# A change to a kernel

A Trainium2 kernel in Tile for eight cores. Each change is traced through the code before it is run; then its result is given, and at the end why.

## The inputs

From the reference program:

~~~python
kernel_name = 'mk_sandwich_d1_jaxref_r4_7a4c79'
_drawn_inputs = setup_float32
def setup_float32(seed: int=0):
    np.random.seed(seed)
    _w = jnp.asarray
    def _L0_attn_setup():
        import jax, jax.numpy as jnp
        import numpy as np
        B, N, D = (8, 256, 256)
        H = 16
        HD = D // H
        key = jax.random.key(0)
        ks = jax.random.split(key, 5)
        s = 0.02
        return {'x': jax.random.normal(ks[0], (B, N, D), dtype=jnp.float32), 'w_attn': jax.random.normal(ks[1], (D, 3 * D), dtype=jnp.float32) * s, 'b_attn': jnp.zeros((3 * D,), dtype=jnp.float32), 'w_proj': jax.random.normal(ks[2], (D, D), dtype=jnp.float32) * s, 'b_proj': jnp.zeros((D,), dtype=jnp.float32)}
    _L0_attn_in = _L0_attn_setup()
    def _L0_ffn_setup():
        import jax, jax.numpy as jnp
        import numpy as np
        D_IN, D_HID = (256, 1024)
        def _ternary(key, shape):
            return jax.random.randint(key, shape, -1, 2).astype(jnp.float32)
        def _tlin(x, w, s):
            return jnp.einsum('bsi,oi->bso', x, w) * s
        key = jax.random.key(0)
        ks = jax.random.split(key, 12)
        inv = lambda fan: 1.0 / np.sqrt(fan).astype(np.float32)
        return {'x': jax.random.normal(ks[0], (4, 512, D_IN), dtype=jnp.float32), 'w1_w': _ternary(ks[1], (D_HID, D_IN)), 'w1_s': jax.random.uniform(ks[2], (D_HID,), dtype=jnp.float32) * inv(D_IN), 'w2_w': _ternary(ks[3], (D_HID, D_IN)), 'w2_s': jax.random.uniform(ks[4], (D_HID,), dtype=jnp.float32) * inv(D_IN), 'h1_w': _ternary(ks[5], (D_HID, D_HID)), 'h1_s': jax.random.uniform(ks[6], (D_HID,), dtype=jnp.float32) * inv(D_HID), 'h2_w': _ternary(ks[7], (D_HID, D_HID)), 'h2_s': jax.random.uniform(ks[8], (D_HID,), dtype=jnp.float32) * inv(D_HID), 'w3_w': _ternary(ks[9], (D_IN, D_HID)), 'w3_s': jax.random.uniform(ks[10], (D_IN,), dtype=jnp.float32) * inv(D_HID)}
    _L0_ffn_in = _L0_ffn_setup()
    _d = {'L0_attn_x': _L0_attn_in['x'], 'L0_attn_w_attn': _L0_attn_in['w_attn'], 'L0_attn_b_attn': _L0_attn_in['b_attn'], 'L0_attn_w_proj': _L0_attn_in['w_proj'], 'L0_attn_b_proj': _L0_attn_in['b_proj'], 'L0_ffn_w1_w': _L0_ffn_in['w1_w'], 'L0_ffn_w1_s': _L0_ffn_in['w1_s'], 'L0_ffn_w2_w': _L0_ffn_in['w2_w'], 'L0_ffn_w2_s': _L0_ffn_in['w2_s'], 'L0_ffn_h1_w': _L0_ffn_in['h1_w'], 'L0_ffn_h1_s': _L0_ffn_in['h1_s'], 'L0_ffn_h2_w': _L0_ffn_in['h2_w'], 'L0_ffn_h2_s': _L0_ffn_in['h2_s'], 'L0_ffn_w3_w': _L0_ffn_in['w3_w'], 'L0_ffn_w3_s': _L0_ffn_in['w3_s']}
    _x0 = _d['L0_attn_x']
    _d['L0_attn_x'] = jax.random.normal(jax.random.fold_in(jax.random.key(0), 1), (1, 4096, 256), dtype=_x0.dtype)
    del _x0
    return _d
def setup_float32(seed=0):
    import zlib
    import numpy as np
    out = dict(_drawn_inputs(seed))
    spreads = {'L0_attn_b_attn': (0.0, 0.1), 'L0_attn_b_proj': (0.0, 0.1)}
    factors = {}
    for name, (base, spread) in spreads.items():
        noise = np.random.default_rng([zlib.crc32(name.encode()), seed]).standard_normal(out[name].shape)
        drawn = base * np.exp(spread * noise) if base else spread * noise
        out[name] = jnp.asarray(drawn.astype(out[name].dtype))
    for name, factor in factors.items():
        out[name] = (out[name] * factor).astype(out[name].dtype)
    return out
def setup_inputs():
    return {k: jnp.asarray(v).astype(jnp.bfloat16) for k, v in setup_float32(0).items()}
~~~

## The kernel

This version passes the check below.

~~~python
import numpy as np
import ml_dtypes
from contextlib import ExitStack
import concourse.bass as bass
from concourse import mybir
BF = mybir.dt.bfloat16
F32 = mybir.dt.float32
ACT = mybir.ActivationFunctionType
ALU = mybir.AluOpType
ENG = mybir.EngineType
CORES = ("core_a", "core_b", "hbm")
GROUPS = [list(range(8))]
D = 256
EPS = 1e-5
CHUNKS = [(0, 256), (256, 384), (384, 512)]
BUDGET = 2048
SAFE_SCORE = 60.0
SAFE_ROW = (SAFE_SCORE * 4.0 / 257.0) ** 2 / 16.0
END = "end"
HOLD = "hold"
LOCK = "lock"
def input_shard_spec():
    return {
        "L0_ffn_w1_w": (CORES, None),
        "L0_ffn_w2_w": (CORES, None),
        "L0_ffn_h1_w": (CORES, None),
        "L0_ffn_h2_w": (CORES, None),
        "L0_ffn_w3_w": (None, CORES),
        "L0_ffn_w1_s": (CORES,),
        "L0_ffn_w2_s": (CORES,),
        "L0_ffn_h1_s": (CORES,),
        "L0_ffn_h2_s": (CORES,),
    }
def _masks():
    k = np.arange(128)[:, None]
    jj = np.arange(16)[None, :]
    return np.stack([(k <= 8 * jj + r) for r in range(8)]).astype(ml_dtypes.bfloat16)
def _slack():
    return (8 * np.arange(128)[:, None] + 7 - np.arange(1032)[None, :]).astype(np.float32)
def _stream():
    out, cur, fill = [], [], 0
    for ci, (c0, c1) in enumerate(CHUNKS):
        d0, d1 = c0 // 16, c1 // 16
        kbs = [0] + list(range(max(d0, 1), d1)) + list(range(1, d0))
        for Q in range(4):
            for kb in kbs:
                lo = max(c0, 16 * kb)
                if kb == 0 and cur and fill + c1 - c0 > 512:
                    out.append((cur, fill))
                    cur, fill = [], 0
                while lo < c1:
                    n = min(c1 - lo, 512 - fill)
                    cur.append((ci, Q, kb, lo, n, fill, kb == 0 and lo == c0, kb == kbs[-1], kb == kbs[-1] and lo + n == c1))
                    fill += n
                    lo += n
                    if fill == 512:
                        out.append((cur, fill))
                        cur, fill = [], 0
    if cur:
        out.append((cur, fill))
    return out
def kernel(tc, ins, outs):
    nc = tc.nc
    x = ins["L0_attn_x"]
    out = outs[0]
    pid = nc.sync.partition_id()
    iddram = nc.inline_tensor(np.eye(128).astype(ml_dtypes.bfloat16), name="kident")
    mdram = nc.inline_tensor(_masks(), name="kmasks")
    bdram = nc.inline_tensor(np.kron(np.eye(8), np.ones((16, 16))).astype(ml_dtypes.bfloat16), name="kblk")
    fdram = nc.inline_tensor(_slack(), name="kslack")
    with ExitStack() as es:
        P1 = es.enter_context(tc.tile_pool(name="persist", bufs=1))
        PW = es.enter_context(tc.tile_pool(name="work", bufs=3))
        PP = es.enter_context(tc.tile_pool(name="probs", bufs=6))
        OP = es.enter_context(tc.tile_pool(name="psO", bufs=1, space=bass.MemoryType.PSUM))
        MP = es.enter_context(tc.tile_pool(name="psM", bufs=1, space=bass.MemoryType.PSUM))
        eS = ExitStack()
        SP = eS.enter_context(tc.tile_pool(name="psS", bufs=3, space=bass.MemoryType.PSUM))
        e0 = ExitStack()
        P0 = e0.enter_context(tc.tile_pool(name="early", bufs=1))
        def st(nm="s"):
            return SP.tile([128, 2, 512], F32, tag="s", name=nm)
        def mt(nm):
            return MP.tile([128, 512], F32, tag="m", name=nm)[:]
        def ot():
            return OP.tile([128, 512], F32, tag="po", name="po")
        xkv = P0.tile([128, 4, D], BF, name="xkv")
        nc.sync.dma_start(out=xkv[:], in_=x[0].rearrange("(c t p) d -> c p t d", c=8, p=128)[bass.ds(pid, 1)].rearrange("o p t d -> (o p) t d"))
        xq = P1.tile([128, 4, D], BF, name="xq")
        nc.sync.dma_start(out=xq[:], in_=x[0].rearrange("(t p r) d -> r p t d", r=8, p=128)[bass.ds(pid, 1)].rearrange("o p t d -> (o p) t d"))
        dmask = P1.tile([128, 16], BF, name="dmask")
        nc.sync.dma_start(out=dmask[:], in_=mdram[bass.ds(pid, 1)].rearrange("o p f -> (o p) f"))
        wa = P0.tile([128, 2, 768], BF, name="wa")
        nc.scalar.dma_start(out=wa[:], in_=ins["L0_attn_w_attn"][:, :].rearrange("(c p) f -> p c f", p=128))
        ba = P0.tile([1, 768], BF, name="ba")
        nc.scalar.dma_start(out=ba[:], in_=ins["L0_attn_b_attn"][:].unsqueeze(0))
        ident = P1.tile([128, 128], BF, name="ident")
        nc.scalar.dma_start(out=ident[:], in_=iddram[:, :])
        blk = P0.tile([128, 128], BF, name="blk")
        nc.scalar.dma_start(out=blk[:], in_=bdram[:, :])
        wraw = P0.tile([128, 2816], BF, name="wraw")
        nc.sync.dma_start(out=wraw[:, 0:256], in_=ins["L0_ffn_w1_w"][:, :])
        nc.sync.dma_start(out=wraw[:, 256:512], in_=ins["L0_ffn_w2_w"][:, :])
        nc.sync.dma_start(out=wraw[:, 512:1536], in_=ins["L0_ffn_h1_w"][:, :])
        nc.sync.dma_start(out=wraw[:, 1536:2560], in_=ins["L0_ffn_h2_w"][:, :])
        nc.sync.dma_start(out=wraw[:, 2560:2816].rearrange("p (a i) -> p a i", a=2), in_=ins["L0_ffn_w3_w"][:, :].rearrange("(a p) i -> p a i", p=128))
        wp = P1.tile([128, 4, D], BF, name="wp")
        scol = P0.tile([128, 6], BF, name="scol")
        scf = P0.tile([128, 6], F32, name="scf")
        diag = P0.tile([128, 6, 128], BF, name="diag")
        vaug = [P1.tile([128, 32, 8, 32], BF, name=f"vaug{o}") for o in range(2)]
        qT = P1.tile([128, 4, 512], BF, name="qT")
        kown = P0.tile([128, 4, 512], BF, name="kown")
        vown = P0.tile([128, 2, 4, 128], BF, name="vown")
        wown = P0.tile([128, 2816], BF, name="wown")
        kall = P1.tile([128, 4, 8, 512], BF, name="kall")
        vall = [P0.tile([128, 8, 512], BF, name=f"vall{o}") for o in range(2)]
        wall = P1.tile([128, 8, 2816], BF, name="wall")
        two_ones = float(np.array([0x3F803F80], np.uint32).view(np.float32)[0])
        ALL = slice(0, 128)
        def ln_stats(src_list, parts=None):
            n = len(src_list)
            parts = parts or [ALL] * n
            r = parts[0] if n == 1 else ALL
            st6 = PW.tile([128, n, 6], F32, tag="st6", name="st6")
            mv = PW.tile([128, n, 2], F32, tag="mv", name="mv")
            if any(p != r for p in parts):
                nc.vector.memset(mv[:], 1.0)
            for i, s in enumerate(src_list):
                nc.vector.bn_stats(st6[parts[i], i, :], s)
            for i, s in enumerate(src_list):
                nc.vector.bn_aggr(mv[parts[i], i, :], st6[parts[i], i, :])
            ve = PW.tile([128, n], F32, tag="ve", name="ve")
            nc.vector.tensor_scalar(ve[r], mv[r, :, 1], EPS, None, ALU.add)
            rs = PW.tile([128, n], F32, tag="rs", name="rs")
            nc.gpsimd.tensor_tensor(rs[r], ve[r], mhalf[r, 0:n], op=ALU.pow)
            return mv, rs
        def normalize(dst, src, mv, rs, t, eng=None, r=ALL):
            (eng or nc.vector).tensor_scalar(dst, src, mv[r, t, 0:1], rs[r, t:t + 1], ALU.subtract, ALU.mult)
        mhalf = P1.tile([128, 8], F32, name="mhalf")
        mxq = P1.tile([128, 2], F32, name="mxq")
        ones = P1.tile([1, 128], BF, name="ones")
        warm = P1.tile([128, 128], BF, name="warm")
        wqk = P0.tile([128, 2, 2, 16, 32], BF, name="wqk")
        brow = P0.tile([1, 2, 16, 32], BF, name="brow")
        bcol = P0.tile([128, 2, 4], F32, name="bcol")
        onec = P0.tile([128, 1], BF, name="onec")
        bq4 = P0.tile([128, 4], F32, name="bq4")
        flag = P0.tile([1, 1], mybir.dt.int32, name="flag")
        xT = {}
        def spin(n, late=False):
            if n == 0:
                return
            pw = ot()[:] if late else mt("spin")
            for _ in range(n):
                nc.tensor.matmul(pw[:, 0:128], lhsT=warm[:], rhs=warm[:], start=True, stop=True)
        xnt = {}
        def norm(nm, src, mv, rs):
            xnt[nm] = []
            for t in range(4):
                xn = PW.tile([128, D], BF, tag="xn", name="xn", bufs=4)
                normalize(xn[:], src[:, t, :], mv, rs, t)
                xnt[nm].append(xn)
        def trans(nm, h, eng):
            if h == 0:
                xT[nm] = P0.tile([128, 2, 512], BF, name="xT_" + nm)
            ps = st()
            pt = ps[:].rearrange("p a b -> p (a b)").bitcast(BF)
            for i in range(2):
                for c in range(2):
                    nc.tensor.transpose(pt[:, 256 * i + 128 * c:256 * i + 128 * c + 128], xnt[nm][2 * h + i][:, 128 * c:128 * c + 128], ident[:])
            o_ = xT[nm][:, :, 256 * h:256 * h + 256].rearrange("p c (i f) -> p i c f", i=2)
            i_ = pt[:, 0:512].rearrange("p (i c f) -> p i c f", i=2, c=2)
            if eng == "s":
                nc.scalar.copy(o_, i_)
            else:
                nc.vector.tensor_copy(o_, i_)
        def qk(which, nm, Q, dst, eng):
            ps = st()
            for h in range(2):
                for c in range(2):
                    nc.tensor.matmul(ps[:, 0, 256 * h:256 * h + 256], lhsT=wqk[:, which, c, 4 * Q:4 * Q + 4, :].rearrange("p h d -> p (h d)"), rhs=xT[nm][:, c, 256 * h:256 * h + 256], start=(c == 0), stop=(c == 1))
            b = bcol[:, which, Q:Q + 1]
            if which == 0 and eng == "v":
                nc.vector.tensor_scalar(dst, ps[:, 0, :], b, 0.25, ALU.add, ALU.mult)
            elif which == 0:
                nc.scalar.activation(dst, ps[:, 0, :], ACT.Identity, bias=bq4[:, Q:Q + 1], scale=0.25)
            elif eng == "v":
                nc.vector.tensor_scalar(dst, ps[:, 0, :], b, None, ALU.add)
            else:
                nc.scalar.activation(dst, ps[:, 0, :], ACT.Identity, bias=b)
        def vproj(tt):
            ps = st()
            for i in range(2):
                t = 2 * tt + i
                for c in range(2):
                    nc.tensor.matmul(ps[:, i, 0:256], lhsT=xT["kv"][:, c, 128 * t:128 * t + 128], rhs=wa[:, c, 512:768], start=(c == 0), stop=(c == 1))
            (nc.vector.tensor_copy if tt else nc.scalar.copy)(vown[:, :, 2 * tt:2 * tt + 2, :].rearrange("p o t f -> p t o f"), ps[:, :, 0:256].rearrange("p t (o f) -> p t o f", o=2))
        with tc.manual_schedule(engines={ENG.PE, ENG.Activation, ENG.DVE, ENG.Pool}):
            nc.vector.memset(warm[:], 0.0)
            nc.vector.memset(ones[:], 1.0)
            nc.vector.memset(mhalf[:], -0.5)
            nc.vector.memset(onec[:], 1.0)
            nc.vector.memset(brow[:], 0.0)
            nc.vector.memset(brow[:, 1, :, 16:17], 1.0)
            nc.gpsimd.memset(wqk[:], 0.0)
            for o in range(2):
                nc.gpsimd.memset(vaug[o][:].rearrange("p k h d -> p (k h) d")[:, :, 16:32].bitcast(F32), two_ones)
            spin(38)
            nc.scalar.copy(brow[:, :, :, 0:16], ba[:, 0:512].rearrange("p (t h d) -> p t h d", t=2, d=16))
            for c in range(2):
                nc.scalar.copy(wqk[:, :, c, :, 0:16], wa[:, c, 0:512].rearrange("p (t h d) -> p t h d", t=2, d=16))
            pg = ot()[:].rearrange("p (a b) -> p a b", a=2)
            for which in range(2):
                for o in range(2):
                    f0 = 256 * which + 128 * o
                    dst = pg[:, which, 128 * o:128 * o + 128]
                    for c in range(2):
                        nc.tensor.matmul(dst, lhsT=wa[:, c, f0:f0 + 128], rhs=wa[:, c, f0:f0 + 128], start=(c == 0), stop=False)
                    nc.tensor.matmul(dst, lhsT=ba[:, f0:f0 + 128], rhs=ba[:, f0:f0 + 128], start=False, stop=True)
            pb = st()
            for which in range(2):
                for Q in range(4):
                    nc.tensor.matmul(pb[:, 0, 4 * which + Q:4 * which + Q + 1], lhsT=brow[:, which, 4 * Q:4 * Q + 4, :].rearrange("p h d -> p (h d)"), rhs=ones[:, 0:1], start=True, stop=True)
            nc.scalar.copy(bcol[:].rearrange("p w q -> p (w q)"), pb[:, 0, 0:8])
            nc.scalar.mul(bq4[:], pb[:, 0, 0:4], 0.25)
            spin(18)
            mvk, rsk = ln_stats([xkv[:, t, :] for t in range(4)])
            mvq, rsq = ln_stats([xq[:, t, :] for t in range(4)])
            norm("kv", xkv, mvk, rsk)
            trans("kv", 0, "s")
            spin(6)
            trans("kv", 1, "s")
            spin(9)
            norm("q", xq, mvq, rsq)
            qk(1, "kv", 0, kown[:, 0, :], "s")
            gq = P0.tile([128, 256], F32, name="gq")
            nc.vector.tensor_tensor(gq[:].rearrange("p (o f) -> p o f", o=2), pg[:, 0, 0:256].rearrange("p (o f) -> p o f", o=2), blk[:].unsqueeze(1).broadcast_to([128, 2, 128]), op=ALU.mult)
            gg = P0.tile([128, 256], F32, name="gg")
            nc.vector.tensor_tensor(gg[:], gq[:], pg[:, 1, 0:256], op=ALU.mult)
            gr = P0.tile([128, 2], F32, name="gr")
            nc.vector.tensor_reduce(gr[:], gg[:].rearrange("p (o f) -> p o f", o=2), axis=mybir.AxisListType.X, op=ALU.add)
            okf = P0.tile([128, 2], BF, name="okf")
            nc.vector.tensor_scalar(okf[:], gr[:], SAFE_ROW, None, ALU.is_le)
            trans("q", 0, "s")
            vproj(0)
            trans("q", 1, "v")
            vproj(1)
            pf = st()
            for o in range(2):
                nc.tensor.matmul(pf[0:1, 0, 0:1], lhsT=okf[:, o:o + 1], rhs=onec[:], start=(o == 0), stop=(o == 1))
            nc.vector.tensor_copy(flag[:], pf[0:1, 0, 0:1])
            qk(0, "q", 0, qT[:, 0, :], "v")
            qk(1, "kv", 1, kown[:, 1, :], "v")
            qk(0, "q", 1, qT[:, 1, :], "s")
            qk(1, "kv", 2, kown[:, 2, :], "v")
            qk(0, "q", 2, qT[:, 2, :], "s")
            last_t = CHUNKS[-1][0] // 128
            nc.vector.tensor_copy(mxq[:, 0:1], mvq[:, last_t, 0:1])
            nc.vector.tensor_scalar(mxq[:, 1:2], mvq[:, last_t, 1:2], EPS, None, ALU.add)
            nsafe = nc.values_load(flag[0:1, 0:1], min_val=0, max_val=256)
            qk(1, "kv", 3, kown[:, 3, :], "v")
            qk(0, "q", 3, qT[:, 3, :], "s")
        order = [("k", 0), ("v", 0), ("k", 1), ("k", 2), ("v", 1), ("k", 3)]
        with tc.collective(replica_groups=GROUPS, shared_outs=[kall[:]] + [t[:] for t in vall], sems=6) as cc:
            for i, (nm, a) in enumerate(order):
                dst = kall[:, a] if nm == "k" else vall[a][:]
                src = kown[:, a, :] if nm == "k" else vown[:, a, :, :].rearrange("p a f -> p (a f)")
                cc.remote_dma_broadcast_einops(dst, src, remote_sem=cc.sems[i], repeat="R p f -> S p R f")
            for i, (nm, a) in enumerate(order):
                cc.wait_inc(cc.sems[i], 16, acquire=[kall[:, a] if nm == "k" else vall[a][:]])
        with tc.If(nsafe < 256, preferred_fallthrough_block=False):
            slack = wqk[:].rearrange("p a c h d -> p (a c h d)").bitcast(F32)
            pen = wown[:, 0:2048].bitcast(F32)
            sm = xT["kv"][:].rearrange("p c f -> p (c f)").bitcast(F32)
            mneg = xT["q"][:, 0, 0:128]
            mx = PW.tile([128, 8], F32, tag="mx", name="mx", bufs=1)
            mm1 = PW.tile([128, 1], F32, tag="mm1", name="mm1", bufs=1)
            rowm = PW.tile([128, 4], F32, tag="rowm", name="rowm", bufs=1)
            nc.vector.memset(rowm[:], 0.0)
            for p in range(4):
                nc.vector.memset(rowm[32 * p:32 * p + 32, p:p + 1], 1.0)
            qz = [xT["q"][:, 1, 128 * p:128 * p + 128] for p in range(4)]
            tcol = PW.tile([128, 4], F32, tag="tcol", name="tcol", bufs=1)
            nc.sync.dma_start(out=slack, in_=fdram[:, bass.ds(7 - pid, 1024)])
            for t in range(4):
                nc.vector.memset(tcol[:, t:t + 1], 1024.0 * t)
            nc.vector.memset(mneg, 0.0)
            qv = qT[:].rearrange("p q (t f) -> p (q t) f", t=4)
            with tc.For_i(0, 4, 1) as Q:
                with tc.For_i(0, 4, 1) as t:
                    qd = qv[:, bass.ds(4 * Q + t, 1), :].rearrange("p o f -> p (o f)")
                    for p in range(4):
                        nc.vector.tensor_scalar(qz[p], qd, rowm[:, p:p + 1], None, ALU.mult)
                    for g in range(4):
                        nc.vector.tensor_scalar(pen, slack, tcol[:, bass.ds(t, 1)], -1024.0 * g, ALU.add, ALU.add)
                        nc.vector.tensor_scalar(pen, pen, 0.0, 1e30, ALU.min, ALU.mult)
                        for p in range(4):
                            ps = st()
                            for i in range(2):
                                nc.tensor.matmul(ps[:, i, :], lhsT=qz[p], rhs=kall[:, bass.ds(Q, 1), 2 * g + i, :].rearrange("p o f -> p (o f)"), start=True, stop=True)
                            for i in range(2):
                                nc.vector.tensor_tensor(sm, ps[:, i, :], pen[:, 512 * i:512 * i + 512], op=ALU.add)
                                nc.vector.tensor_reduce(mx[:, 4 + i:5 + i], sm, axis=mybir.AxisListType.X, op=ALU.max)
                            if g == 0:
                                nc.vector.tensor_tensor(mx[:, p:p + 1], mx[:, 4:5], mx[:, 5:6], op=ALU.max)
                            else:
                                nc.vector.tensor_tensor(mx[:, 6:7], mx[:, 4:5], mx[:, 5:6], op=ALU.max)
                                nc.vector.tensor_tensor(mx[:, p:p + 1], mx[:, p:p + 1], mx[:, 6:7], op=ALU.max)
                    for p in range(4):
                        nc.vector.tensor_scalar(mneg[:, 32 * p + 16:32 * p + 17], mx[:, p:p + 1], -1.0, None, ALU.mult)
                    ps = st()
                    pt = ps[:].rearrange("p a b -> p (a b)").bitcast(BF)
                    nc.tensor.transpose(pt[:, 0:128], mneg, ident[:])
                    nc.vector.tensor_tensor(qd, qd, pt[:, 0:128], op=ALU.add)
        nc.gpsimd.memset(wp[:], 0.0)
        for p in range(4):
            nc.sync.dma_start(out=wp[32 * p:32 * p + 16, :, :], in_=ins["L0_attn_w_proj"][:, :].rearrange("(q p d) f -> p d q f", p=4, d=16)[p])
        nc.sync.dma_start(out=wp[16:17, 0, :], in_=ins["L0_attn_b_proj"][:].unsqueeze(0))
        bv = P0.tile([128, 4], BF, name="bv")
        nc.gpsimd.memset(bv[:], 0.0)
        for p in range(4):
            nc.sync.dma_start(out=bv[32 * p:32 * p + 16, :], in_=ins["L0_attn_b_attn"][512:768].rearrange("(q p d) -> p d q", p=4, d=16)[p], allow_slow_non_contiguous=True)
        nc.sync.dma_start(out=bv[16:17, 0:1], in_=onec[0:1, 0:1])
        brow2 = brow[:, 0].rearrange("p h d -> p (h d)").rearrange("p (i f) -> p i f", i=2)
        for i, nm in enumerate(["w1_s", "w2_s", "h1_s", "h2_s"]):
            nc.sync.dma_start(out=scol[:, i:i + 1], in_=ins["L0_ffn_" + nm][:].unsqueeze(1), allow_slow_non_contiguous=True)
        nc.sync.dma_start(out=scol[:, 4:6], in_=ins["L0_ffn_w3_s"][:].rearrange("(a p) -> p a", p=128), allow_slow_non_contiguous=True)
        def vcopy(o, r0, r1):
            nc.vector.tensor_copy(vaug[o][:, 4 * r0:4 * r1, :, 0:16], vall[o][:, r0:r1, :].rearrange("p r (t h d) -> p (r t) h d", h=8, d=16))
        def setup():
            nc.vector.tensor_copy(scf[:], scol[:])
            nc.vector.tensor_scalar(scf[:, 1:2], scf[:, 1:2], 0.5, None, ALU.mult)
            for i in range(6):
                nc.vector.tensor_scalar(diag[:, i, :], ident[:], scf[:, i:i + 1], None, ALU.mult)
            kind = [0] * 2 + [1] * 2 + [2] * 8 + [3] * 8 + [4, 5]
            for g in range(0, 22, 4):
                n = min(4, 22 - g)
                pt = mt("wt")
                for i in range(g, g + n):
                    nc.tensor.matmul(pt[:, 128 * (i - g):128 * (i - g) + 128], lhsT=wraw[:, 128 * i:128 * i + 128], rhs=diag[:, kind[i], :], start=True, stop=True)
                nc.vector.tensor_copy(wown[:, 128 * g:128 * g + 128 * n], pt[:, 0:128 * n])
                yield END
            for r in range(0, 4, 2):
                vcopy(1, r, r + 2)
                yield END
            for o in range(2):
                for r in (4, 6):
                    vcopy(o, r, r + 2)
                    yield END
            for c in range(2):
                h = slice(128 * c, 128 * c + 128)
                ps = mt("bp")
                for Q in range(4):
                    nc.tensor.matmul(ps[0:1, 0:128], lhsT=bv[:, Q:Q + 1], rhs=wp[:, Q, h], start=(Q == 0), stop=(Q == 3))
                nc.vector.tensor_copy(brow2[:, 0, h], ps[0:1, 0:128])
                nc.vector.tensor_tensor(brow2[:, 1, h], ps[0:1, 0:128], brow2[:, 0, h], op=ALU.subtract)
                if c == 0:
                    yield END
            for i in range(2):
                nc.sync.dma_start(out=wp[16 + i:17 + i, 0, :], in_=brow2[:, i, :])
        shuf = [16 + (i % 16) for i in range(32)]
        rows = [[(t, slice(max(c0, 128 * t) - 128 * t, min(c1, 128 * t + 128) - 128 * t)) for t in range(c0 // 128, -(-c1 // 128))] for c0, c1 in CHUNKS]
        x1s = [P1.tile([128, len(a), D], F32, name=f"x1_{i}") for i, a in enumerate(rows)]
        aT = [P1.tile([128, 4, c1 - c0], BF, name=f"aT{i}") for i, (c0, c1) in enumerate(CHUNKS)]
        ofins = [P1.tile([128, len(a), D], BF, name=f"ofin{i}") for i, a in enumerate(rows)]
        class Tl:
            pass
        def make_tiles():
            ts = []
            for pieces, w in _stream():
                for pp in range(2):
                    t = Tl()
                    t.pieces, t.w, t.pp = pieces, w, pp
                    ts.append(t)
            return ts
        po_of = {}
        later = []
        def emit_S(t):
            t.s = st()
            for (_, Q, kb, lo, n, off, *_) in t.pieces:
                for i in range(2):
                    p = 2 * t.pp + i
                    nc.tensor.matmul(
                        t.s[:, i, off:off + n],
                        lhsT=kall[32 * p:32 * p + 32, Q, kb // 4, 128 * (kb % 4):128 * (kb % 4) + 128],
                        rhs=qT[32 * p:32 * p + 32, Q, lo:lo + n],
                        start=True, stop=True, tile_position=(32 * p, 0))
        def emit_E(t):
            t.pr = PP.tile([128, 2, 512], BF, tag="pr", name="pr")
            nc.scalar.activation(t.pr[:, :, 0:t.w], t.s[:, :, 0:t.w], ACT.Exp)
            for (_, _, kb, lo, n, off, *_) in t.pieces:
                a, b = max(lo, 16 * kb), min(lo + n, 16 * kb + 16)
                if a < b:
                    v = t.pr[:, :, off + a - lo:off + b - lo]
                    nc.vector.tensor_tensor(v, v, dmask[:, a - 16 * kb:b - 16 * kb].unsqueeze(1).broadcast_to([128, 2, b - a]), op=ALU.mult)
        def finish_heads(ci, Q):
            w = CHUNKS[ci][1] - CHUNKS[ci][0]
            end = ci == len(CHUNKS) - 1 and Q == 3
            po = po_of[ci, Q]
            oc = po
            if not end:
                oc = PW.tile([128, 256], F32, tag="oc", name="oc", bufs=2)
                nc.vector.tensor_copy(oc[:, 0:w], po[:, 0:w])
            rb = PW.tile([128, 256], F32, tag="rb", name="rb", bufs=2)
            nc.vector.stream_shuffle(rb[:, 0:w], oc[:, 0:w], shuf)
            def scale(a, b):
                nc.vector.reciprocal(rb[:, a:b], rb[:, a:b])
                nc.vector.tensor_tensor(aT[ci][:, Q, a:b], oc[:, a:b], rb[:, a:b], op=ALU.mult)
            if end:
                scale(0, w)
            else:
                later.extend(lambda a=a: scale(a, min(a + 128, w)) for a in range(0, w, 128))
        def emit_PV(ta, t, pieces):
            for k, (ci, Q, kb, lo, n, off, first, kend, done_) in enumerate(pieces):
                c0 = CHUNKS[ci][0]
                if first:
                    po_of[ci, Q] = ot()
                for p in range(4):
                    nc.tensor.matmul(
                        po_of[ci, Q][32 * p:32 * p + 32, lo - c0:lo - c0 + n],
                        lhsT=vaug[Q // 2][:, kb, 4 * (Q % 2) + p, :],
                        rhs=(ta, t)[p // 2].pr[:, p % 2, off:off + n],
                        start=first, stop=done_, tile_position=(0, 32 * p))
                if done_:
                    finish_heads(ci, Q)
                    if Q == 3 and ci < len(CHUNKS) - 1:
                        queue.append([ci, ffn(ci, False), 0])
                    return pieces[k + 1:]
            return []
        def ffn(ci, last):
            c0, c1 = CHUNKS[ci]
            w = c1 - c0
            nt = len(rows[ci])
            x1, ofin = x1s[ci], ofins[ci]
            pr = [r for _, r in rows[ci]]
            xqr = [xq[r, t, :] for t, r in rows[ci]]
            cl = [slice(128 * t + r.start - c0, 128 * t + r.stop - c0) for t, r in rows[ci]]
            def bank(nm):
                return tb(nm, last) if last or tail else mt(nm)
            def mm(dst, lhsT, rhs, k, n, pos=None):
                nc.tensor.matmul(dst, lhsT=lhsT, rhs=rhs, start=(k == 0), stop=(k == n - 1), **({"tile_position": (0, pos)} if pos is not None else {}))
            def rowmm(dst, t, lhsT, rhs, k, n):
                mm(dst[pr[t], 256 * t:256 * t + 256], lhsT, rhs, k, n, None if pr[t] == ALL else pr[t].start)
            def copy_rows(dst, src, eng):
                full = [t for t in range(nt) if pr[t] == ALL]
                if full:
                    eng(dst[:, 0:len(full), :], src[:, 0:256 * len(full)].rearrange("p (t f) -> p t f", t=len(full)))
                for t in range(nt):
                    if pr[t] != ALL:
                        eng(dst[pr[t], t, :], src[pr[t], 256 * t:256 * t + 256])
            ysb = None if last else PL.tile([128, nt, D], F32, tag=f"z{ci}", name="ysb", bufs=1)
            if not last:
                for _ in range(nt + 1):
                    yield -2
            if not last:
                yield LOCK
            py = bank("py")
            for t in range(nt):
                for Q in range(4):
                    if last and Q == 3:
                        yield -4
                    yield 256
                    rowmm(py, t, aT[ci][:, Q, cl[t]], wp[:, Q, :], Q, 4)
            if last:
                ysb = py[:, 0:256 * nt].rearrange("p (t f) -> p t f", t=nt)
            else:
                copy_rows(ysb, py, nc.vector.tensor_copy)
                yield END
            mv, rs = ln_stats([ysb[pr[t], t, :] for t in range(nt)], pr)
            yield -6 if last else -2
            eng = nc.vector if last else nc.gpsimd
            for t in range(nt):
                yn = PW.tile([128, D], F32, tag="ynl" if last else "yn", name="yn", bufs=1 if last else 2)
                r = pr[t]
                if last:
                    sm = PW.tile([128, 4], F32, tag="smal", name="sm", bufs=1)
                    nc.vector.scalar_tensor_tensor(yn[r], ysb[r, t, :], mv[r, t, 0:1], xqr[t], ALU.subtract, ALU.mult, accum_out=sm[r, 0:1])
                    nc.vector.tensor_scalar(sm[r, 1:2], sm[r, 0:1], 2.0 / D, None, ALU.mult)
                    nc.vector.tensor_scalar(yn[r], ysb[r, t, :], mv[r, t, 0:1], None, ALU.subtract)
                    nc.vector.scalar_tensor_tensor(sm[r, 2:3], mv[r, t, 1:2], rs[r, t:t + 1], sm[r, 1:2], ALU.mult, ALU.add)
                    nc.vector.scalar_tensor_tensor(sm[r, 3:4], sm[r, 2:3], rs[r, t:t + 1], mxq[r, 1:2], ALU.mult, ALU.add)
                    nc.vector.tensor_scalar(sm[r, 3:4], sm[r, 3:4], EPS, None, ALU.max)
                    rs2 = PW.tile([128, 1], F32, tag="rs2", name="rs2", bufs=1)
                    nc.gpsimd.tensor_tensor(rs2[r], sm[r, 3:4], mhalf[r, 0:1], op=ALU.pow)
                    nc.vector.scalar_tensor_tensor(x1[r, t, :], yn[r], rs[r, t:t + 1], xqr[t], ALU.mult, ALU.add)
                else:
                    normalize(yn[r], ysb[r, t, :], mv, rs, t, eng, r)
                    eng.tensor_tensor(x1[r, t, :], yn[r], xqr[t], op=ALU.add)
            for _ in range(0 if last else nt):
                yield -2
            if last:
                mv, rs = mxq[:].unsqueeze(1), rs2
            else:
                mv, rs = ln_stats([x1[pr[t], t, :] for t in range(nt)], pr)
            yield -7 if last else -2
            x2T = PL.tile([128, 2, w], BF, name=f"x2T{ci}")
            xns = []
            for t in range(nt):
                xn = PW.tile([128, D], BF, tag="xn", name="xn", bufs=4)
                normalize(xn[pr[t]], x1[pr[t], t, :], mv, rs, t, eng, pr[t])
                xns.append(xn)
            if last:
                calm.append(True)
            if not last:
                yield -2
                yield -3
            if not last:
                yield LOCK
            pt = bank("pt").bitcast(BF)
            for t in range(nt):
                for c in range(2):
                    yield 128
                    nc.tensor.transpose(pt[:, w * c + cl[t].start:w * c + cl[t].stop], xns[t][pr[t], 128 * c:128 * c + 128], ident[pr[t], pr[t]])
            nc.vector.tensor_copy(x2T[:], pt[:, 0:2 * w].rearrange("p (c f) -> p c f", c=2))
            yield -1 if last else END
            if last:
                hts = [PP.tile([128, 8, w], BF, tag="pr", name=f"hl{i}") for i in range(3)]
            else:
                hts = [PL.tile([128, 8, w], BF, tag=f"h{ci}", bufs=3, name=f"h{ci}_{i}") for i in range(2)]
            h0 = hts[1]
            G = 256 // w
            if last:
                for R0 in range(0, 8, G):
                    pu = [bank("pu"), bank("pv")]
                    for i in range(2):
                        for r in range(G):
                            for c in range(2):
                                yield w
                                mm(pu[i][:, r * w:r * w + w], wall[:, R0 + r, 256 * i + 128 * c:256 * i + 128 * c + 128], x2T[:, c, :], c, 2)
                    u, u2 = [a[:, 0:G * w].rearrange("p (r f) -> p r f", r=G) for a in pu]
                    g = PW.tile([128, G, w], F32, tag="gg", name="g", bufs=2)
                    nc.scalar.activation(g[:], u, ACT.Tanh, scale=0.5)
                    v = PW.tile([128, G, w], BF, tag="vv", name="v", bufs=3)
                    nc.scalar.copy(v[:], u2)
                    gb = PW.tile([128, G, w], BF, tag="gb", name="gb", bufs=3)
                    nc.vector.scalar_tensor_tensor(gb[:], g[:], 1.0, u, ALU.add, ALU.mult)
                    if R0:
                        nc.vector.tensor_tensor(h0[:, R0 - G:R0, :], prev[0][:], prev[1][:], op=ALU.mult)
                    prev = (gb, v)
                nc.vector.tensor_tensor(h0[:, 8 - G:8, :], prev[0][:], prev[1][:], op=ALU.mult)
                yield -4
            else:
                g = hts[0]
                rpb = min(4, 512 // w)
                nr = rpb // 2
                pre = PL.tile([128, 8, 2, w], BF, name=f"pre{ci}")
                def tanh(R):
                    nc.scalar.activation(g[:, R:R + 2 * nr, :], pre[:, R:R + 2 * nr, 0, :], ACT.Tanh, scale=0.5)
                def gate(R):
                    v = slice(R, R + 2 * nr)
                    nc.vector.scalar_tensor_tensor(pre[:, v, 0, :], g[:, v, :], 1.0, pre[:, v, 0, :], ALU.add, ALU.mult)
                    nc.vector.tensor_tensor(h0[:, v, :], pre[:, v, 0, :], pre[:, v, 1, :], op=ALU.mult)
                for R0 in range(0, 8, nr):
                    if R0 >= 3 * nr and R0 // nr % 2:
                        tanh(R0 - 3 * nr)
                    if R0 >= 4 * nr and R0 // nr % 2 == 0:
                        gate(R0 - 4 * nr)
                    yield LOCK
                    pu = bank("pu")
                    for r in range(nr):
                        for i in range(2):
                            o = (2 * r + i) * w
                            for c in range(2):
                                yield w
                                mm(pu[:, o:o + w], wall[:, R0 + r, 256 * i + 128 * c:256 * i + 128 * c + 128], x2T[:, c, :], c, 2)
                    nc.vector.tensor_copy(pre[:, R0:R0 + nr, :, :].rearrange("p r i f -> p (r i f)"), pu[:, 0:2 * nr * w])
                    yield END
                gate(8 - 4 * nr)
                yield -2
                tanh(8 - 2 * nr)
                yield -2
                gate(8 - 2 * nr)
                yield -2
            src = h0
            for li in range(2):
                if last:
                    dst = hts[2 - 2 * li]
                    for R0 in range(0, 8, G):
                        ph = bank("ph")
                        for R in range(R0, R0 + G):
                            for k in range(8):
                                b = 512 + 1024 * li + 128 * k
                                yield w
                                mm(ph[:, w * (R - R0):w * (R - R0) + w], wall[:, R, b:b + 128], src[:, k, :], k, 8)
                        nc.scalar.activation(dst[:, R0:R0 + G, :], ph[:, 0:G * w].rearrange("p (r f) -> p r f", r=G), ACT.Gelu)
                        yield END
                else:
                    dst = PL.tile([128, 8, w], BF, tag=f"h{ci}", bufs=3, name=f"h{li + 1}_{ci}")
                    prh = pre[:].rearrange("p r i f -> p (r i f)").rearrange("p (l r f) -> p l r f", l=2, r=8)[:, li]
                    kept = 0
                    for R0 in range(0, 8, rpb):
                        yield LOCK
                        ph = bank("ph")
                        for r in range(rpb):
                            R = R0 + r
                            for k in range(8):
                                b = 512 + 1024 * li + 128 * k
                                yield w
                                mm(ph[:, r * w:r * w + w], wall[:, R, b:b + 128], src[:, k, :], k, 8)
                        if tail:
                            if kept:
                                nc.scalar.activation(dst[:, 0:kept], prh[:, 0:kept], ACT.Gelu)
                                kept = 0
                            nc.scalar.activation(dst[:, R0:R0 + rpb, :], ph[:, 0:rpb * w].rearrange("p (r f) -> p r f", r=rpb), ACT.Gelu)
                        else:
                            nc.vector.tensor_copy(prh[:, R0:R0 + rpb, :], ph[:, 0:rpb * w].rearrange("p (r f) -> p r f", r=rpb))
                            kept = R0 + rpb
                        yield END
                    if (ci, li) == (0, 1) and kept:
                        held.append((dst, prh))
                        while held:
                            yield HOLD
                    else:
                        both = len(held)
                        for d, p in held:
                            nc.scalar.activation(d[:], p, ACT.Gelu)
                        held.clear()
                        if kept:
                            nc.scalar.activation(dst[:], prh, ACT.Gelu)
                        yield -20 if both else -12 if kept else -7
                src = dst
            z = None if last else PL.tile([128, nt, D], F32, tag=f"z{ci}", name="z", bufs=1)
            if not last:
                yield LOCK
            pz = bank("pz") if last else mt("pz")
            for t in range(nt):
                for k in range(8):
                    yield 256
                    rowmm(pz, t, src[:, k, cl[t]], wall[:, k, 2560:2816], k, 8)
            if last:
                z = pz[:, 0:256 * nt].rearrange("p (t f) -> p t f", t=nt)
            else:
                copy_rows(z, pz, nc.scalar.copy if tail else nc.vector.tensor_copy)
                yield END
            mv, rs = ln_stats([z[pr[t], t, :] for t in range(nt)], pr)
            for t in range(nt):
                if not last:
                    yield -1
                while near and not calm and not last:
                    yield HOLD
                zn = PW.tile([128, D], F32, tag="ynl" if last else "yn", name="zn", bufs=1 if last else 2)
                r = pr[t]
                if last:
                    nc.vector.tensor_scalar(zn[r], z[r, t, :], mv[r, t, 0:1], None, ALU.subtract)
                    nc.vector.scalar_tensor_tensor(ofin[r, t, :], zn[r], rs[r, t:t + 1], x1[r, t, :], ALU.mult, ALU.add)
                else:
                    normalize(zn[r], z[r, t, :], mv, rs, t, eng, r)
                    eng.tensor_tensor(ofin[r, t, :], zn[r], x1[r, t, :], op=ALU.add)
            yield END
        def gather(ci):
            oall = PL.tile([128, 8, len(rows[ci]), D], BF, name=f"oall{ci}")
            if ci == len(CHUNKS) - 1:
                ((t, r),) = rows[ci]
                parts = [(a, a + 32, 0, 1) for a in range(r.start, r.stop, 32)]
            elif any(r != ALL for _, r in rows[ci]):
                parts = [(r.start, r.stop, i, i + 1) for i, (t, r) in enumerate(rows[ci])]
            else:
                parts = [(0, 128, 0, len(rows[ci]))]
            with tc.collective(replica_groups=GROUPS, shared_outs=[oall[min(p[0] for p in parts):max(p[1] for p in parts)]], sems=len(parts)) as cc:
                for i, (a, b, u, v) in enumerate(parts):
                    cc.remote_dma_broadcast_einops(oall[a:b, :, u:v, :].rearrange("p r t d -> p r (t d)"), ofins[ci][a:b, u:v, :].rearrange("p t d -> p (t d)"), remote_sem=cc.sems[i], repeat="R p f -> S p R f")
                for i, (a, b, u, v) in enumerate(parts):
                    cc.wait_inc(cc.sems[i], 16, acquire=[oall[a:b, :, u:v, :]])
            for i, (a, b, u, v) in enumerate(parts):
                for t in range(u, v):
                    (nc.scalar if i % 2 else nc.sync).dma_start(out=out[0].rearrange("(t p r) d -> t p r d", p=128, r=8)[rows[ci][t][0], a:b], in_=oall[a:b, :, t, :])
        tail = []
        turn = [0, 0]
        def tb(nm, last):
            turn[last] += 1
            return TP.tile([128, 512], F32, tag=f"t{(1 + turn[1]) % 6 if last else turn[0] % 2}", name=nm)[:]
        held = []
        calm = []
        near = []
        owner = [None]
        tiles = make_tiles()
        n = len(tiles)
        queue = [[None, setup(), 0]]
        done = []
        def advance(e, budget, pe):
            while True:
                if e[2] is LOCK:
                    if not pe:
                        return "blocked", budget
                    if owner[0] is not None:
                        return HOLD, budget
                    owner[0] = e
                    e[2] = 0
                elif e[2]:
                    if not pe:
                        return "blocked", budget
                    if budget < e[2]:
                        return "spent", budget
                    budget -= e[2]
                    e[2] = 0
                try:
                    r = next(e[1])
                except StopIteration:
                    done.append(e[0])
                    queue.remove(e)
                    return "done", budget
                if r is LOCK:
                    e[2] = LOCK
                    continue
                if r is END or r is HOLD:
                    if r is END and owner[0] is e:
                        owner[0] = None
                    return r, budget
                if r <= 0:
                    return -r, budget
                e[2] = r
        def keep_clock(n):
            if n:
                sp = mt("hold")
                for _ in range(n):
                    nc.tensor.matmul(sp, lhsT=warm[:], rhs=wall[:, 0, 0:512], start=True, stop=True)
        spare = [0]
        waiting = []
        def run_bg(budget, first=True):
            if first:
                waiting.clear()
            budget += spare[0]
            pe, idle = True, 0
            for e in sorted(queue, key=lambda e: e is not owner[0]):
                if any(e is v for v in waiting):
                    continue
                r, budget = advance(e, budget, pe)
                if r in ("end", "spent"):
                    pe = False
                elif r == HOLD:
                    idle = max(idle, 2)
                elif r not in ("done", "blocked"):
                    idle = max(idle, r)
                    waiting.append(e)
            spare[0] = 0 if pe else min(budget, BUDGET // 2)
            if owner[0] is None and (pe or idle >= 7) and first:
                keep_clock(min(idle, int(budget) // 512 if idle < 7 else idle + 3))
        def step(j):
            if j >= n - 6:
                near.append(True)
            emit_E(tiles[j])
            emit_E(tiles[j + 1])
            if j == 0:
                vcopy(0, 0, 2)
                vcopy(0, 2, 4)
            for f in later[:1]:
                f()
            del later[:1]
            if j + 2 < n:
                emit_S(tiles[j + 2])
                emit_S(tiles[j + 3])
            rest = []
            if 4 <= j < n - 4:
                run_bg(BUDGET // 2)
            if j >= 2:
                rest = emit_PV(tiles[j - 2], tiles[j - 1], tiles[j - 1].pieces)
            if 4 <= j < n - 2:
                run_bg(BUDGET // 2, j >= n - 4)
            if rest:
                emit_PV(tiles[j - 2], tiles[j - 1], rest)
        MANUAL = {ENG.PE, ENG.Activation, ENG.DVE}
        j = 0
        with tc.manual_schedule(engines=MANUAL):
            emit_S(tiles[0])
            emit_S(tiles[1])
            while queue:
                step(j)
                j += 2
        with tc.collective(replica_groups=GROUPS, shared_outs=[wall[:]], sems=1) as cc:
            cc.remote_dma_broadcast_einops(wall[:], wown[:], remote_sem=cc.sems[0], repeat="R p f -> S p R f")
            cc.wait_inc(cc.sems[0], 16, acquire=[wall[:]])
        e0.close()
        PL = es.enter_context(tc.tile_pool(name="late", bufs=1, reuse_waits="tile"))
        with tc.manual_schedule(engines=MANUAL | {ENG.Pool}):
            while j < n:
                step(j)
                j += 2
            emit_PV(tiles[n - 2], tiles[n - 1], tiles[n - 1].pieces)
            eS.close()
            TP = es.enter_context(tc.tile_pool(name="psT", bufs=1, space=bass.MemoryType.PSUM, reuse_waits="tile"))
            tail.append(True)
            fill = list(queue)
            e = [len(CHUNKS) - 1, ffn(len(CHUNKS) - 1, True), 0]
            queue.append(e)
            while e in queue:
                r, _ = advance(e, 1e9, True)
                if r == "done":
                    break
                n512 = 0 if r == "end" else r
                left = 512 * n512
                pe = n512 > 0
                for f in fill:
                    while f in queue:
                        k, left = advance(f, left, pe)
                        if k != "end" or left < 512:
                            break
                spin(int(left) // 128, True)
            while queue:
                run_bg(1e9)
        for ci in range(len(CHUNKS)):
            gather(ci)
~~~

## The check

Each version is built for the chip and then run in the instruction-level simulator with its race detector on. The run must end, and the outputs must be finite and agree with the reference within bounds. A version can fail by a data race, a semaphore race, a deadlock, NaN or inf, wrong values, a read of memory that it has not written, or a refusal by the build. The simulator fills memory that was never written with NaN and refuses most reads of bytes that still belong to an earlier tile. Tile gives a tile its slot at its first write; tiles of one tag take their slots in the order in which the code first writes them, while other ready work may be reordered; a deadlock over slots is found when the kernel is built.

## Change 1, to the kernel above

~~~diff
--- before.py
+++ after.py
@@ -13,7 +13,7 @@
 D = 256
 EPS = 1e-5
 CHUNKS = [(0, 256), (256, 384), (384, 512)]
-BUDGET = 2048
+BUDGET = 1792
 SAFE_SCORE = 60.0
 SAFE_ROW = (SAFE_SCORE * 4.0 / 257.0) ** 2 / 16.0
 END = "end"
@@ -669,7 +669,8 @@
         turn = [0, 0]
         def tb(nm, last):
             turn[last] += 1
-            return TP.tile([128, 512], F32, tag=f"t{(1 + turn[1]) % 6 if last else turn[0] % 2}", name=nm)[:]
+            return TP.tile([128, 512], F32, tag=f"t{2 + turn[1] % 4 if last else turn[0] % 2}", name=nm)[:]
+        two = []
         held = []
         calm = []
         near = []
@@ -751,12 +752,12 @@
                 emit_S(tiles[j + 2])
                 emit_S(tiles[j + 3])
             rest = []
-            if 4 <= j < n - 4:
+            if two and 4 <= j < n - 4:
                 run_bg(BUDGET // 2)
             if j >= 2:
                 rest = emit_PV(tiles[j - 2], tiles[j - 1], tiles[j - 1].pieces)
             if 4 <= j < n - 2:
-                run_bg(BUDGET // 2, j >= n - 4)
+                run_bg(BUDGET // 2 if two else BUDGET, j >= n - 4 or not two)
             if rest:
                 emit_PV(tiles[j - 2], tiles[j - 1], rest)
         MANUAL = {ENG.PE, ENG.Activation, ENG.DVE}
@@ -770,6 +771,7 @@
         with tc.collective(replica_groups=GROUPS, shared_outs=[wall[:]], sems=1) as cc:
             cc.remote_dma_broadcast_einops(wall[:], wown[:], remote_sem=cc.sems[0], repeat="R p f -> S p R f")
             cc.wait_inc(cc.sems[0], 16, acquire=[wall[:]])
+        two.append(True)
         e0.close()
         PL = es.enter_context(tc.tile_pool(name="late", bufs=1, reuse_waits="tile"))
         with tc.manual_schedule(engines=MANUAL | {ENG.Pool}):
~~~

### Trace

1. The hunks.
   - `BUDGET` 2048 → 1792: the column allowance of `run_bg` and its cap on `spare`.
   - `tb`: the last chunk's PSUM tags become t2..t5 instead of all six; the other chunks keep t0 and t1. A list `two` is created.
   - `step`: until `two` is filled, the first `run_bg` is skipped and the second gets the whole `BUDGET` with `first` true.
   - `two.append(True)` follows the `wall` collective and precedes `PL`.

2. Name check. `two = []` runs before the first `step` call, which starts inside the manual schedule further down. `step` reads it as a closure and never assigns it, so it is bound.

3. How many steps does `setup` need now? `advance` returns at each END, so one `run_bg` moves it one yield. `range(0, 22, 4)` gives 6 yields, `range(0, 4, 2)` gives 2, the `o`/`r` pair gives 4, and `c == 0` gives 1. With the final return that makes 14 advances. Before, there were two per step, j=4..16. Now there is one per step, j=4..30.

4. Could `queue.append([ci, ffn(ci, False), 0])` happen before that? If so, `while queue` would keep running and `ffn` would touch `PL`, not yet bound. Chunk 0 has 256·16−16·120 = 2176 columns per Q. Q0 ends at 2176 (fill 128), Q1 at 4352 (fill 256), Q2 at 6528 (fill 384). Q3's kb 0 gives 384+256 > 512, so the stream flushes; Q3 starts pair 13 and ends 128 columns into pair 17. PV of pair 17 is emitted at j=36. The setup loop leaves after j=30, three steps earlier. `PL` exists in time.

5. Are the `vaug` writes still ahead of PV in emission?
   - `vcopy(1, 0, 2)` is advance 7, at j=16; `vcopy(1, 2, 4)` is advance 8, at j=18, after that step's first `emit_PV`.
   - Q2 begins at column 4352, in pair 8, whose PV is at j=18 and needs only kb 0, written at j=16.
   - Kb 8 of Q2 begins at 4352+1600 = 5952, in pair 11, at j=24. That is after j=18.
   - Kb 16..31 are advances 9..12, at j=20..26. Chunk 1 first reads them from pair 17 onward, at j=36 or later. `vaug[0]` kb 0..15 is copied at j=0.

6. Can `keep_clock` read `wall` before the collective? During setup an END sets `pe` False with idle 0, so it is not called. On the 14th advance "done" leaves `pe` True and idle 0, and `min(0, ...)` is 0. From j=32 to 34 the queue is empty and idle is 0 again.

7. The collective is now emitted after j=30. `wown` is complete at advance 6, j=14. PE's first `wall` use can come at j=36 or later and is ordered by `acquire=[wall[:]]`. Nothing printed makes the broadcast depend on a later PE instruction, so a stall is possible but no cycle. `diag`, `bv` and `brow` from `P0` have their last uses inside `setup`, before `e0.close()`.

8. The new tags. Last-chunk calls: py t3, pt t4, then pu/pv for R0=0 t5,t2; R0=2 t3,t4; R0=4 t5,t2; R0=6 t3,t4. Eight `ph` follow as t5,t2,t3,t4,..., and pz (call 19) takes t5. Is any slot rewritten before its readers are issued? R0=2 reuses py and pt: py's last reader is the `yn` subtraction, and pt's is the `x2T` copy, both earlier in program order. R0=4 reuses R0=0, whose tanh, copy and `gb` were emitted before the next matmuls. `ph` on t5 replaces pu of R0=4, also read by then. Every wait points backwards, so in-order queues cannot cycle. The `first_mm` zero region the Trainium skill describes is one bank's, and each tag has its own.

9. Fill chunks alternate t0/t1 under `owner`; their readers are emitted before END. They no longer share a tag with the last chunk, and six tags still fit the six banks freed by `eS.close()`.

10. Does the smaller budget break HOLD? ffn 0 needs about 2048+512+8192+32768 = 43520 columns to reach its hold; j=36..76 offers about 37600, so it gets there after ffn 1 enters at about j=78. Could ffn 1 then finish first, leaving `while held` forever? ffn 0 is first in the stable sort and retakes the lock after each END; ffn 1 has over 20000 columns ahead and clears `held` at (1,0) or (1,1). If `tail` arrives first, `kept` is emptied and no hold starts.

11. The other hold, `while near and not calm`, ends when the last chunk appends `calm`. Then at most one `mv`/`rs` pair per chunk is live, three in all, matching bufs=3; `xn` needs 2+1+1 of 4.

12. Forecast: no fault found; values do not change, only order. The riskiest place is the doubled setup length against the first `ffn` append, closed by j=30 against j=36; next is `vaug[1]`, written at j=16 and read at j=18. A pass is expected, with residual doubt over slot order in the shifted interleaving.

Verdict before the run: it passes the check (chance of passing: 88 in 100).

### Result

The version passed the check.

## Why change 1 passed

A near version deadlocked:

~~~text
concourse.bass_interp.DeadlockException: Deadlock detected!
Tile pu_4768 (needed by I-4770, InstMatmult from kernel.py::442) is waiting for a slot of tag 't0' of pool 'psT' (bufs=1); all of that tag's slots are held by ph_4730.
If the tiles on a line above must be live at the same time, raise bufs= for their tag or give some of them another tag.
Core 0, ins I-4771, InstMatmult from kernel.py::442 deadlocked waiting for instruction I-4770, InstMatmult from kernel.py::442 to start in instruction I-4771
Core 0, ins I-4772, InstMatmult from kernel.py::442 deadlocked waiting for instruction I-4771, InstMatmult from kernel.py::442 to start in instruction I-4772
[cut]
~~~

From that version to this one:

~~~diff
--- before.py
+++ after.py
@@ -670,5 +670,5 @@
         def tb(nm, last):
             turn[last] += 1
-            return TP.tile([128, 512], F32, tag=f"t{(1 + turn[1]) % 6 if last else turn[0] % 2}", name=nm)[:]
+            return TP.tile([128, 512], F32, tag=f"t{2 + turn[1] % 4 if last else turn[0] % 2}", name=nm)[:]
         two = []
         held = []
~~~

The riskiest place is the PSUM tag of the last chunk's tiles. During the tail, `advance(f, left, pe)` can return "spent" in the middle of a filler chunk's tile. Its remaining matmuls and its reader are then emitted only after more of the last chunk's work.

If the last chunk's next tile has the same tag, its matmul waits for that slot, while the matmuls that would let the slot go stand behind it on PE. `owner` does not prevent this, because the last chunk never yields LOCK.

The code closes it with `2 + turn[1] % 4`: the last chunk uses t2 to t5, and fillers use t0 and t1 through `turn[0] % 2`. The tag sets are disjoint.

The near version differs only in that line. Under `(1 + turn[1]) % 6` the last chunk's fifth call, `pu` for R0=2, gives t0. The message shows `pu_4768` waiting for t0, held by `ph_4730`: likely that `pu` against a filler's unfinished `ph`, though the message does not name the chunks.

The kernel before the change shares t0 and t1 in the same way, and passed. Likely its interleaving left no filler tile half done at that point; the changed `BUDGET` and `run_bg` calls shift it. That one tag-slot cannot be held by two live tiles is the message's rule.

On a chip. No chip run of this version is shown, and a pass in the simulator leaves that open.

The trace in hindsight. The forecast was right. Step 9 decided it: "They no longer share a tag with the last chunk". Step 8's tag walk recounts correctly: py t3, pt t4, `pu`/`pv` t5,t2 then t3,t4 twice over, `ph` from t5, pz t5.

Step 10 is false in "enters at about j=78". Chunk 1 has 2624 columns per Q; 128 + 4·2624 = 10624 ends in pair 37, so ffn 1 is appended at j=76. Its "about 37600" counts a whole `BUDGET` at j=36, where ffn 0 is appended only after the first `run_bg`; 20.5 steps of 1792 give at most 36736, and the order that the step concludes stands.

Step 12 is false in "The riskiest place is the doubled setup length": the near version has that same schedule, and its run broke on the tag sharing.

Step 12's "values do not change, only order" is not secured by the code: before `tail` a filler's `ph` is rounded to bf16 in `prh` before Gelu, and under `tail` Gelu reads the fp32 `ph` directly, so work that moves into the tail can round differently. The pass shows only that the outputs stay within bounds.

The pass settles step 12's doubt over slot order for this interleaving.

To carry over. When a change moves where a background generator is paused, check whether a PSUM tile it leaves half written shares a tag with tiles the foreground will emit next on the same in-order PE queue; a lock that the foreground never takes does not protect that slot.
